# A change to a kernel

A Trainium2 kernel in raw Bass. Each change is traced through the code before it is run; then its result is given, and at the end why.

## The inputs

The reference program's inputs, by name, type and shape:

~~~text
x: float32 [16, 512, 128]
adj: float32 [512, 512]
L0_gnn_node_vec1: float32 [512, 10]
L0_gnn_node_vec2: float32 [10, 512]
L0_gnn_W: float32 [896, 128]
L0_gnn_b: float32 [128]
L1_gnn_W1: float32 [256, 128]
L1_gnn_b1: float32 [256]
L1_gnn_g1: float32 [256]
L1_gnn_be1: float32 [256]
L1_gnn_W2: float32 [128, 256]
L1_gnn_b2: float32 [128]
L1_gnn_g2: float32 [128]
L1_gnn_be2: float32 [128]
L2_gnn_Wg0: float32 [128, 128]
L2_gnn_bg0: float32 [128]
L2_gnn_Wg1: float32 [128, 128]
L2_gnn_bg1: float32 [128]
L2_gnn_Wih: float32 [4, 512, 128]
L2_gnn_Whh: float32 [4, 512, 128]
L2_gnn_bih: float32 [4, 512]
L2_gnn_bhh: float32 [4, 512]
L3_gnn_alpha_train: float32 [512]
L3_gnn_w: float32 [128, 128]
L3_gnn_d: float32 [128]
L3_gnn_fc_in_w: float32 [128, 128]
L3_gnn_fc_in_b: float32 [128]
~~~

## The kernel

This version passes the check below. Parts that the changes do not touch are left out, as marked.

~~~python
from contextlib import ExitStack
from math import comb
import concourse.bass as bass
from concourse import mybir
F32 = mybir.dt.float32
F32R = mybir.dt.float32r
ALU = mybir.AluOpType
ACT = mybir.ActivationFunctionType
AX_X = mybir.AxisListType.X
P = 128
B = 16
N = 512
D = 128
NT = N // P
HID = 256
HT = HID // P
SKIPS = 4
GB = 2
G = B // GB
STEPS = 8
DT = 1.0 / STEPS
EPS = 1e-5
# ... lines 23 to 26 left out
def need(eng, sem, value):
    if isinstance(value, int) and value <= 0:
        return
    eng.wait_ge(sem, value)
class Chain:
    def __init__(self, eng, sem):
        self.eng, self.sem, self.base, self.n = eng, sem, 0, 0
    def link(self, ins):
        self.n += 1
        ins.then_inc(self.sem, 1)
        self.eng.wait_ge(self.sem, self.base + self.n)
def f32(ap):
    return ap.bitcast(F32)
def program(nc, x_t, adj_n, adj_t, nv1_t, nv2, l0_w, l0_b, w1_t, bn1, w2_t, bn2, wg, bg0, bg1,
            wih_t, whh_t, bih, bhh, alpha, l3_w_t, l3_d, fc_w, fc_b, eye, out):
    o2_dram = nc.dram_tensor("o2_spill", (B, P, N), F32, kind="Internal").ap()
    x1_dram = nc.dram_tensor("x1_spill", (B, P, N), F32, kind="Internal").ap()
    x2_dram = nc.dram_tensor("x2_spill", (B, P, N), F32, kind="Internal").ap()
    with ExitStack() as whole:
        def sem(name):
            return whole.enter_context(nc.semaphore(name))
        def sb(name, shape, dt=F32):
            return whole.enter_context(nc.sbuf_tensor(name, shape, dt))
        exponent = whole.enter_context(nc.sbuf_tensor("exponent", [P, 8], F32))
        psum = whole.enter_context(nc.psum_tensor("psum", [P, 8, 512], F32))
        banks = [psum[:, i, :] for i in range(8)]
        ident = whole.enter_context(nc.sbuf_tensor("ident", [P, P], F32))
        scale2 = whole.enter_context(nc.sbuf_tensor("scale2", [P, 1], F32))
        shift2 = whole.enter_context(nc.sbuf_tensor("shift2", [P, 1], F32))
# ... lines 56 to 67 left out
        xt, x1 = sb("xt", [P, 2, N]), sb("x1", [P, 2, NT, D])
# ... lines 69 to 71 left out
        first_half(nc, sem, psum, banks, ident, exponent, scale2, shift2, x_t, adj_n, adj_t, nv1_t, nv2, l0_w, l0_b,
                   w1_t, bn1, w2_t, bn2, eye, wg, wih_t, whh_t, bih, bhh, adj_h, adj_l, wih_h, wih_l, whh_h, whh_l,
                   wg_h, wg_l, gate_bias, row_sums, x1_dram, o2_dram, raw, xt, x1, small, small_in, steps)
        second_half(nc, sem, psum, wg_parts, banks, ident, exponent, scale2, shift2, adj_h, adj_l, wih_h, wih_l, whh_h, whh_l,
                    wg_h, wg_l, gate_bias, row_sums, x1_dram, o2_dram, x2_dram, raw, xt, x1, small, steps, out)
class Roots:
    def __init__(self, asked, rooted, exponent):
        self.asked, self.rooted, self.exponent, self.base, self.n = asked, rooted, exponent, 0, 0
    def ask(self, dve, ins):
        self.n += 1
        ins.then_inc(self.asked, 1)
        dve.wait_ge(self.rooted, self.base + self.n)
    def answer(self, nc, pool, ap):
        self.n += 1
        pool.wait_ge(self.asked, self.base + self.n)
        nc.gpsimd.tensor_tensor(ap, ap, self.exponent[:, 0:ap.shape[-1]], ALU.pow).then_inc(self.rooted, 1)
def moments(nc, chain, stats, mv, tiles):
    even, odd = stats[:, 0:tiles, 0:3], stats[:, 0:tiles, 3:6]
    nc.vector.tensor_tensor(mv[:, 0, :], even[:, :, 1], odd[:, :, 1], ALU.add)
    nc.vector.tensor_tensor(mv[:, 1, :], even[:, :, 1], odd[:, :, 1], ALU.subtract)
    chain.link(nc.vector.tensor_tensor(mv[:, 2, :], even[:, :, 2], odd[:, :, 2], ALU.add))
    nc.vector.tensor_scalar(mv[:, 0, :], mv[:, 0, :], -0.5, None, ALU.mult)
    nc.vector.tensor_scalar(mv[:, 2, :], mv[:, 2, :], 1.0 / D, EPS, ALU.mult, ALU.add)
    chain.link(nc.vector.scalar_tensor_tensor(out=mv[:, 1, :], in0=mv[:, 1, :], scalar=0.25, in1=mv[:, 1, :],
                                              op0=ALU.mult, op1=ALU.mult))
class Norm:
    def __init__(self, sb, name, tiles):
        self.tiles = tiles
        self.stats, self.mv = sb(name + "_stats", [P, tiles, 6]), sb(name + "_mv", [P, 3, tiles])
        self.rstd, self.shift = sb(name + "_rstd", [P, tiles]), sb(name + "_shift", [P, tiles])
PAIRED = B // 2
# ... lines 103 to 107 left out
def first_half(nc, sem, psum, banks, ident, exponent, scale2, shift2, x_t, adj_n, adj_t, nv1_t, nv2, l0_w, l0_b,
               w1_t, bn1, w2_t, bn2, eye, wg, wih_t, whh_t, bih, bhh, adj_h, adj_l, wih_h, wih_l, whh_h, whh_l,
               wg_h, wg_l, gate_bias, row_sums, x1_dram, o2_dram, raw, xt, x1, small, small_in, steps):
    RANK = nv2.shape[0]
    with ExitStack() as ctx:
        def sb(name, shape, dt=F32):
            return ctx.enter_context(nc.sbuf_tensor(name, shape, dt))
# ... lines 115 to 120 left out
        x1h, x1l = (shared[:, 1, 2 * i:2 * i + 2, :].rearrange("p i (t d) -> p i t d", d=D) for i in range(2))
        ahat_h, ahat_l = shared[:, 2, :, :], shared[:, 3, :, :]
        w1h, w1l = sb("w1h", [P, HID], F32R), sb("w1l", [P, HID], F32R)
        w2 = sb("w2", [P, HT, D])
# ... lines 125 to 127 left out
        bn1s, bn2s = sb("bn1s", [P, 3, HT]), sb("bn2s", [P, 3])
# ... lines 129 to 135 left out
        z = sb("z", [P, HT, B, N])
# ... lines 137 to 145 left out
        zstats = sb("zstats", [P, HT, B, 6])
        stats, mv = sb("stats", [P, 2 * NT, 6]), sb("mv", [P, 3, 2 * NT])
        rstd, shift = sb("rstd", [P, 2 * NT]), sb("shift", [P, 2 * NT])
        zmv, sc1, sh1 = sb("zmv", [P, HT, 2]), sb("sc1", [P, HT]), sb("sh1", [P, HT])
        o2 = xt
        ostats, omv = sb("ostats", [P, B, 6]), sb("omv", [P, 2])
# ... lines 152 to 156 left out
        asked, rooted = sem("asked"), sem("rooted")
# ... lines 158 to 169 left out
        shift_ready = sem("shift_ready")
        x1_ready, x1_hi, x1_lo, x1_stored = sem("x1_ready"), sem("x1_hi"), sem("x1_lo"), [sem("x1_stored0"), sem("x1_stored1")]
        agg_done, agg_hi, agg_lo = sem("agg_done"), sem("agg_hi"), sem("agg_lo")
        z_done, z_kept, z_counted = sem("z_done"), sem("z_kept"), sem("z_counted")
        bn1_ready = sem("bn1_ready")
        r_ready, row_summed = sem("r_ready"), sem("row_summed")
        o2_done, o2_kept, o2_counted, o2_stored = sem("o2_done"), sem("o2_kept"), sem("o2_counted"), [sem("o2_stored0"), sem("o2_stored1")]
        k_alpha, rates_ready, cols_ready, k_bc, rates_spread, an_ready, at_ready = (
            sem(k) for k in ("k_alpha", "rates_ready", "cols_ready", "k_bc", "rates_spread", "an_ready", "at_ready"))
        nat_hi, nat_lo, at_hi, sums_spread = sem("nat_hi"), sem("nat_lo"), sem("at_hi"), sem("sums_spread")
# ... lines 180 to 185 stand in the diff
                + [(wg_h[:], wg_l[:], wgs[:])])
        def kept_in(q):
            return range(2 * (q - 2), 2 * (q - 1)) if 2 <= q < PAIRED else range(0)
        def scaled_block(t, k):
            first = 3 * (t % 2)
            if k < 2:
                return psum[:, first + 2, :].rearrange("p (i k d) -> p i k d", i=2, k=2)[:, :, k, :]
# ... lines 193 to 196 left out
        def stores_before(b, par):
            return 8 * (b - par)
        def phase_a(slot):
            for q in range(PAIRED + 2):
                slot(q, q < PAIRED, q + 1 < PAIRED, 1 <= q <= PAIRED, q >= 2)
        @block.sync
        def _(sp):
# ... lines 204 to 208 left out
            for dst, src in ((w1raw, w1_t), (w2[:], w2_t), (bn1s[:], bn1), (bn2s[:], bn2), (wgs[:], wg), (bihs[:], bih), (bhhs[:], bhh)):
                sp.dma_start(dst, src).then_inc(c_rest, 16)
            def slot(q, now, more, one, two):
                if more:
# ... lines 213 to 219 left out
                if one and now:
                    for i in range(2):
                        sp.wait_ge(x1_ready, 2 * q - 1 + i)
                        sp.dma_start(x1_dram[2 * q - 2 + i], x1[:, i, :, :].rearrange("p t d -> p (t d)")).then_inc(x1_stored[i], 16)
# ... lines 224 to 228 left out
            def spill(b, par):
                sp.wait_ge(o2_kept, b + 1)
                sp.dma_start(o2_dram[b], o2[:, par, :]).then_inc(o2_stored[par], 16)
            sp.wait_ge(kept_lo, len(KEPT))
            sp.dma_start(logits, adj_n).then_inc(c_an, 16)
            for b in range(B - 2):
                spill(b, b % 2)
            for par in range(2):
                sp.wait_ge(x1_stored[par], 16 * (B // 2 - 1))
                sp.wait_ge(o2_stored[par], 16 * (B // 2 - 1))
# ... lines 239 to 241 left out
        def _(pool):
            roots = Roots(asked, rooted, exponent)
            nc.gpsimd.memset(exponent[:], -0.5).then_inc(exponent_ready, 1)
            pool.wait_ge(exponent_ready, 1)
            def split_x(q, i):
                pool.wait_ge(xt_hi, 2 * q + i + 1)
                nc.gpsimd.tensor_tensor(xtl[:, i, :], xt[:, i, :], f32(xth[:, i, :]), ALU.subtract).then_inc(xt_lo, 1)
# ... lines 249 to 252 left out
            def split_x1(q, i):
                pool.wait_ge(x1_hi, 2 * q + i + 1)
                nc.gpsimd.tensor_tensor(x1l[:, i, :, :], x1[:, i, :, :], f32(x1h[:, i, :, :]), ALU.subtract).then_inc(x1_lo, 1)
            def low_ahat(t):
                pool.wait_ge(ahat_hi, t + 1)
                nc.gpsimd.tensor_tensor(ahat_l[:, t, :], ahat[:, t, :], f32(ahat_h[:, t, :]), ALU.subtract).then_inc(ahat_lo, 1)
            def low_w1():
                pool.wait_ge(w1_hi, 1)
                nc.gpsimd.tensor_tensor(w1l[:], w1raw, f32(w1h[:]), ALU.subtract).then_inc(w1_lo, 1)
            def low_kept(n):
# ... lines 263 to 270 stand in the diff
                    if kept:
                        low_kept(kept[t])
                    if now:
                        add_bias(q, t)
                    if q == 1:
                        low_ahat(2 + t)
                    elif one and q < PAIRED:
                        split_x1(q - 1, t)
                if q == 0:
                    roots.answer(nc, pool, dinv[:])
                if now:
                    add_bias(q, 2)
                if more:
# ... lines 284 to 289 stand in the diff
                    split_x(q + 1, 1)
                if q == 0:
                    low_ahat(0)
# ... lines 293 to 301 stand in the diff
                split_x(0, i)
            pool.wait_ge(c_adjt, 16)
            for t in range(NT):
                ins = nc.gpsimd.tensor_tensor(diag[:, t, :], tile(adjt[:, t, :], t), ident[:], ALU.mult)
            ins.then_inc(diag_ready, 1)
            pool.wait_ge(bias_ready, 1)
            phase_a(slot)
# ... lines 309 to 312 left out
            def less_identity():
                pool.wait_ge(c_an, 16)
                pool.wait_ge(kept_lo, len(KEPT))
                for t in range(NT):
                    nc.gpsimd.tensor_tensor(tile(at[:, t, :], t), tile(at[:, t, :], t), ident[:], ALU.subtract)
                    ins = nc.gpsimd.tensor_tensor(tile(an[:, t, :], t), tile(an[:, t, :], t), ident[:], ALU.subtract)
                ins.then_inc(an_ready, 1)
                pool.wait_ge(an_ready, 1)
            def scale_t(t):
                pool.wait_ge(rates_spread, 1)
                nc.gpsimd.tensor_tensor(at[:, t, :], at[:, t, :], rates_bc, ALU.mult).then_inc(at_ready, 1)
            def low_t(t):
                pool.wait_ge(at_hi, t + 1)
                nc.gpsimd.tensor_tensor(at_l[:, t, :], at[:, t, :], f32(at_h[:, t, :]), ALU.subtract)
# ... lines 327 to 334 stand in the diff
            pool.wait_ge(rates_ready, 1)
            spread_diagonal(1, rates)
            less_identity()
            for t in range(NT):
                scale_t(t)
            pool.wait_ge(rates_spread, 2)
            nc.gpsimd.tensor_scalar(sums_bc, rows_bc[:], -1.0, None, ALU.add).then_inc(sums_spread, 1)
# ... lines 342 to 350 left out
            roots.answer(nc, pool, scale2[:])
        @block.scalar
        def _(act):
# ... lines 354 to 357 left out
            def split_x(q, i):
                act.wait_ge(xt_loaded[i], 16 * (q + 1))
                need(act, prod_done, NT * q)
                nc.scalar.copy(xth[:, i, :], xt[:, i, :]).then_inc(xt_hi, 1)
            def relu_logits(t):
                act.wait_ge(pe_setup, t + 1)
                nc.scalar.activation(logits[:, t, :], banks[4 + t][:], ACT.Relu).then_inc(logits_ready, 1)
# ... lines 365 to 391 left out
            for i in range(2):
                ins = nc.scalar.copy(bias_rows[:, i, :], tile(banks[3][:], 0))
# ... lines 394 to 398 left out
                nc.scalar.activation(mix[:, q % 2, :, t, :], scaled_block(t, 1), ACT.Identity,
                                     scale=coef[:, 0, t:t + 1]).then_inc(scaled, 1)
            def spread_dinv():
                act.wait_ge(rooted, 1)
                for t in range(NT):
                    ins = nc.scalar.activation(diag[:, t, :], ident[:], ACT.Identity, scale=dinv[:, t:t + 1])
# ... lines 405 to 411 stand in the diff
                    k = NT * i + t
                    ins = nc.scalar.activation(x1[:, i, t, :], mix[:, q % 2, i, t, :], ACT.Identity,
                                               scale=rstd[:, k:k + 1], bias=shift[:, k:k + 1])
# ... lines 415 to 421 stand in the diff
                act.wait_ge(agg_done, 2 * q + i + 1)
                need(act, z_done, HT * (2 * q - 1 + i))
                nc.scalar.copy(aggh[:, i, :], AGG[i][:]).then_inc(agg_hi, 1)
            def keep_z(q, i):
                b = 2 * q + i
                for h in range(HT):
                    act.wait_ge(z_done, HT * b + h + 1)
                    if b == B - 1:
                        act.wait_ge(z_counted, B)
# ... lines 431 to 440 left out
            def split_kept(n):
                if n == NT:
                    act.wait_ge(c_again, 32)
                high, low, whole = KEPT[n]
                nc.scalar.copy(high, whole).then_inc(kept_hi, 1)
            def slot(q, now, more, one, two):
                if now:
                    scale_first(q, 0)
# ... lines 449 to 455 stand in the diff
                    sum_columns((2, 3))
                if q == 1:
# ... lines 458 to 466 stand in the diff
                    norm(q - 1, 1, range(NT))
                if now:
                    scale_first(q, 2)
                if two:
                    keep_z(q - 2, 1)
                if one and now:
                    split_x1(q - 1, 1)
                if now:
# ... lines 475 to 477 left out
                if more:
# ... lines 479 to 486 left out
                for n in kept_in(q):
# ... lines 488 to 492 left out
            act.wait_ge(kept_lo, len(KEPT))
            act.wait_ge(c_small, 16 * len(small))
            nc.scalar.activation(small["alphas"][:], small["alphas"][:], ACT.Sigmoid).then_inc(k_alpha, 1)
            act.wait_ge(bn1_ready, 1)
            def relu(b):
                for h in range(HT):
                    nc.scalar.activation(z[:, h, b, :], z[:, h, b, :], ACT.Relu,
                                         bias=sh1[:, h:h + 1], scale=sc1[:, h:h + 1]).then_inc(r_ready, 1)
            def keep_spread(v):
                act.wait_ge(k_bc, v + 1)
                if v == 0:
                    nc.scalar.copy(rows_bc[:], banks[2][:]).then_inc(rates_spread, 1)
                else:
                    nc.scalar.copy(rates_bc, banks[3][:]).then_inc(rates_spread, 1)
# ... lines 507 to 515 left out
            for b in range(B):
# ... lines 517 to 520 left out
        def _(dve):
            chain = Chain(dve, dve1)
            roots = Roots(asked, rooted, exponent)
# ... lines 524 to 528 left out
            def logits_max(t):
                dve.wait_ge(logits_ready, t + 1)
                chain.link(nc.vector.reduce_max(smax[:, 0, t:t + 1], logits[:, t, :], AX_X))
# ... lines 532 to 534 left out
            nc.vector.tensor_tensor(wmix_l[:], wmix, f32(wmix_h[:]), ALU.subtract).then_inc(weights_ready, 1)
# ... lines 536 to 539 left out
            chain.link(nc.vector.reduce_sum(coef[:, 0, 0:NT - 1], adjn[:, 0:NT - 1, :], AX_X))
# ... lines 541 to 544 left out
            chain.link(nc.vector.reciprocal(smax[:, 3, :], smax[:, 2, :]))
            chain.link(nc.vector.tensor_tensor(coef[:, 2, :], smax[:, 2, :], smax[:, 3, :], ALU.mult))
            chain.link(nc.vector.tensor_tensor(coef[:, 3, :], coef[:, 2, :], coef[:, 2, :], ALU.mult))
            def ask_dinv():
# ... lines 549 to 551 left out
                chain.link(nc.vector.tensor_tensor(deg[:, 2, :], coef[:, 0, :], deg[:, 0, :], ALU.add))
                chain.link(nc.vector.tensor_tensor(deg[:, 3, :], deg[:, 2, :], deg[:, 1, :], ALU.subtract))
                nc.vector.tensor_scalar(dinv[:], deg[:, 3, :], 1.0, None, ALU.add).then_inc(asked, 1)
            def scale_ahat(tiles):
                dve.wait_ge(dinv_spread, 1)
                dve.wait_ge(pe_setup, NT + 1)
                for t in tiles:
                    nc.vector.scalar_tensor_tensor(out=ahat[:, t, :], in0=adjt[:, t, :], scalar=dinv[:, t:t + 1],
                                                   in1=banks[7][:], op0=ALU.mult, op1=ALU.mult).then_inc(ahat_scaled, 1)
# ... lines 561 to 564 left out
            def combine(q, t):
                m = mix[:, q % 2, :, t, :]
                dve.wait_ge(scaled, NT * q + t + 1)
                for k in (2, 3, 4):
                    chain.link(nc.vector.scalar_tensor_tensor(out=m, in0=scaled_block(t, k), scalar=coef[:, k - 1, t:t + 1],
                                                              in1=m, op0=ALU.mult, op1=ALU.add))
                nc.vector.tensor_tensor(m, m, scaled_block(t, 0), ALU.add).then_inc(mixed, 1)
            def count_z(q, i):
                b = 2 * q + i
                for h in range(HT):
                    if b == B - 1:
                        dve.wait_ge(z_done, HT * b + h + 1)
                        ins = nc.vector.bn_stats(zstats[:, h, b, :], z_banks(q, i)[h][:])
                    else:
                        dve.wait_ge(z_kept, HT * b + h + 1)
                        ins = nc.vector.bn_stats(zstats[:, h, b, :], z[:, h, b, :])
                ins.then_inc(z_counted, 1)
            def count_mix(q, tiles):
                for t in tiles:
                    dve.wait_ge(biased, NT * q + t + 1)
                    for i in range(2):
                        ins = nc.vector.bn_stats(stats[:, NT * i + t, :], mix[:, q % 2, i, t, :])
                return ins
            def low_agg(q, i):
# ... lines 589 to 606 stand in the diff
                    combine(q, 1)
                if q == 0:
# ... lines 609 to 618 stand in the diff
                    combine(q, 2)
                if q == 1:
                    low_x1(0, 1)
                if now:
                    count_mix(q, (0, 1))
                    combine(q, 3)
                    count_mix(q, (2,))
# ... lines 626 to 629 left out
                if now:
                    need(dve, x1_ready, 2 * q)
                    chain.link(count_mix(q, (NT - 1,)))
                    moments(nc, chain, stats, mv, 2 * NT)
                    nc.vector.tensor_tensor(rstd[:], mv[:, 1, :], mv[:, 2, :], ALU.add).then_inc(asked, 1)
                if q == 0:
                    scale_ahat((2, 3))
                if two:
                    count_z(q - 2, 1)
# ... lines 639 to 661 stand in the diff
                                               op0=ALU.mult, op1=ALU.subtract).then_inc(nat_lo, 1)
            for b in range(B):
# ... lines 664 to 679 stand in the diff
        @block.tensor
        def _(pe):
            def keep_busy(times, bank):
                operand = wmix_h[:].rearrange("p k d -> p (k d)")
                for _ in range(times):
                    pe.matmul(banks[bank][:], wmix_h[:, 0, :], operand[:, 0:N], start=True, stop=True)
            pe.wait_ge(ones_ready, 1)
            for _ in range(4):
                pe.matmul(tile(banks[0][:], 0), ones[:], ones[:], start=True, stop=True)
            pe.wait_ge(c_nv, 32)
            for t in range(NT):
                pe.matmul(banks[4 + t][:], tile(nv1s, t), nv2s, start=True, stop=True).then_inc(pe_setup, 1)
            pe.wait_ge(c_w, 48)
            pe.matmul(tile(banks[3][:], 0), ones[0:1, :], bias0[:], start=True, stop=True).then_inc(bias_spread, 1)
            pe.wait_ge(weights_ready, 1)
            def products(q, t):
# ... lines 696 to 698 left out
                need(pe, mixed, NT * q + t - 1)
# ... lines 700 to 706 left out
            def hidden(q, i):
                if q >= PAIRED - 2:
                    pe.wait_ge(agg_lo, 2 * q + i + 1)
                    pe.wait_ge(mixed, NT * PAIRED)
                    pe.wait_ge(z_kept, HT * (2 * (q - 1) + i + 1))
                elif i == 0:
                    pe.wait_ge(agg_lo, 2 * q + 2)
                else:
                    pe.wait_ge(z_kept, HT * (2 * q + 1))
                for h in range(HT):
                    matmul3(pe, z_banks(q, i)[h][:], (tile(w1h[:], h), tile(w1l[:], h)), (aggh[:, i, :], aggl[:, i, :]),
                            True, True).then_inc(z_done, 1)
            def aggregate(q, i):
                pe.wait_ge(x1_lo, 2 * q + i + 1)
                if q < PAIRED - 1:
                    need(pe, z_kept, HT * 2 * q)
                else:
                    pe.wait_ge(agg_lo, 2 * q - 1 + i)
                for t in range(NT):
                    if q == 0 and i == 0:
                        pe.wait_ge(ahat_lo, t + 1)
                    mm = matmul3(pe, AGG[i][:], (x1h[:, i, t, :], x1l[:, i, t, :]), (ahat_h[:, t, :], ahat_l[:, t, :]),
                                 t == 0, t == NT - 1)
                mm.then_inc(agg_done, 1)
            def slot(q, now, more, one, two):
                if now:
# ... lines 733 to 736 left out
                if now:
                    products(q, 1)
                if q == 2:
                    pe.wait_ge(w1_lo, 1)
                if two:
                    hidden(q - 2, 0)
                if q == 1:
                    keep_busy(12, 6)
                if now:
# ... lines 746 to 753 stand in the diff
                    keep_busy(8, 7)
                    pe.wait_ge(dinv_spread, 1)
                    for t in range(NT):
                        mm = pe.matmul(tile(banks[7][:], t), ones[:], diag[:, t, :], start=True, stop=True)
                    mm.then_inc(pe_setup, 1)
                    keep_busy(8, 6)
                if one:
                    for i in range(2):
# ... lines 762 to 772 stand in the diff
                pe.matmul(banks[2 + v][:], ones[:], diags[v].rearrange("p t d -> p (t d)"), start=True, stop=True).then_inc(k_bc, 1)
            pe.wait_ge(z_kept, HT * B)
# ... lines 775 to 781 stand in the diff
BABY = 3
POWERS = [1, 2, 3]
KS = STEPS + 1
ROWS = 2 * BABY
def second_half(nc, sem, psum, wg_parts, banks, ident, exponent, scale2, shift2, adj_h, adj_l, wih_h, wih_l, whh_h, whh_l,
                wg_h, wg_l, gate_bias, row_sums, x1_dram, o2_dram, x2_dram, raw, o2_pair, x1_pair, small, steps, out):
    with ExitStack() as ctx:
        def sb(name, shape, dt=F32):
            return ctx.enter_context(nc.sbuf_tensor(name, shape, dt))
# ... lines 791 to 797 left out
        o2 = [o2_pair[:, (B - 1 - j) % 2, :] for j in range(GB)]
        x2 = [x1_pair[:, (B - 1 - j) % 2, :, :] for j in range(GB)]
# ... lines 800 to 811 left out
        with ExitStack() as early:
            def scratch(name, shape, dt=F32):
                return early.enter_context(nc.sbuf_tensor(name, shape, dt))
# ... lines 815 to 823 left out
        whole = raw[:].rearrange("p a t n -> p (a t n)")
        x3, y, z1 = (whole[:, i * NT * GB * D:(i + 1) * NT * GB * D] for i in range(3))
        x3 = x3.rearrange("p (j t d) -> p j t d", j=GB, t=NT)
        y, z1 = (ap.rearrange("p (t j d) -> p t j d", t=NT, j=GB) for ap in (y, z1))
        y_and_z1 = whole[:, NT * GB * D:3 * NT * GB * D].rearrange("p (k t j d) -> p t j k d", k=2, t=NT, j=GB)
# ... lines 829 to 841 left out
        def whole_state(g, j):
            return whole[:, (NT * GB + j * NT) * D:(NT * GB + (j + 1) * NT) * D] if g == 0 else gate[3 * j][:]
        def wide_first(n):
            return 2 * n if at_start(n) else 4
        def wide_tile(n, t):
            return banks[wide_first(n) + t // 2][:, (t % 2) * 2 * D:(t % 2 + 1) * 2 * D]
# ... lines 848 to 852 left out
        def product_banks(g, j):
            if isinstance(g, int) and g == G - 1:
                return banks[0:2] if j == 1 else banks[2:4]
# ... lines 856 to 899 left out
        FB = banks[4:6]
        UB = banks[6:8]
        HB = [banks[GATE_BANK[1]], FB[0]]
# ... lines 903 to 909 left out
        def halves(ap, half):
# ... lines 911 to 970 left out
        FILL_POOL = [[], ["x3split_0", "turn_0"], ["norm_0", "outsum", "x3sum_1"], [], [], ["x3split_1", "turn_1"], ["norm_1"], [], [], [],
                     ["whole", "x3first"]]
        FILL_SP = [["prep_1"], [], ["norm_0"], ["out_0"], ["ahead_0"], [], ["norm_1"], ["out_1"], ["x3load"], [], []]
        LSTM_NAMES = ("evens_h", "evens_l", "rest_h", "rest_l", "hturn", "whole", "x3load", "x3add", "x3first", "x3early")
        L3_NAMES = ("x3sum", "x3norm", "x3split", "x3low", "x3t", "power1a", "power1b", "power1", "power2", "coefs0",
                    "coefs1", "inner", "innersum", "innerlow", "hlate")
        FRONT_NAMES = ("prep", "turn", "norm", "gather0", "gather1", "weight0", "weight1", "input")
# ... lines 978 to 983 left out
        LAST_POOL = FILL_POOL[:10] + [["whole", "x3early_0", "x3early_1"]]
# ... lines 985 to 999 left out
        START_DVE = ["columns", "turn_0", "turn_1", "weff", "conv_bias", "first_0", "row_sum", "first_1", "gather0_0", "gather0_1", "weight0_0", "weight0_1",
# ... lines 1001 to 1013 left out
        ONCE_POOL = [[], ["turn_0"], ["norm_0"], [], [], ["turn_1"], ["norm_1"], [], [], [], ["whole", "x3first"]]
# ... lines 1015 to 1062 left out
        def _(sp):
            def backwards(n):
                return n * -1 + (B - 1)
            def prep(g, j):
# ... lines 1067 to 1069 left out
                sp.dma_start(o2[j], o2_dram[b]).then_inc(front_loaded[j], 16)
# ... lines 1071 to 1073 left out
            def norm(g, j):
                n = GB * g + j
                sp.wait_ge(x2_ready, n + 1)
                sp.dma_start(x2_dram[n], flat(x2[j])).then_inc(x2_stored[j], 16)
# ... lines 1078 to 1081 left out
            def out_half(g, half):
                tiles = slice(2 * half, 2 * half + 2)
# ... lines 1084 to 1098 left out
            run(None, {"prep": prep, "ahead": prep, "norm": norm, "out": out_piece, "outhalf": out_half, "x3load": x3load},
# ... lines 1100 to 1103 left out
        def _(pool):
            chain = Chain(pool, s["pool_links"])
            def root(norm, asked, shifted, count, tiles=None):
                pool.wait_ge(asked, count)
                tiles = tiles or slice(0, norm.tiles)
                even, odd = norm.stats[:, tiles, 0:3], norm.stats[:, tiles, 3:6]
                mean, gap, var = (norm.mv[:, i, tiles] for i in range(3))
                rstd = norm.rstd[:, tiles]
                nc.gpsimd.tensor_tensor(mean, even[:, :, 1], odd[:, :, 1], ALU.add)
                nc.gpsimd.tensor_tensor(gap, even[:, :, 1], odd[:, :, 1], ALU.subtract)
                chain.link(nc.gpsimd.tensor_tensor(var, even[:, :, 2], odd[:, :, 2], ALU.add))
                nc.gpsimd.tensor_scalar(mean, mean, -0.5, None, ALU.mult)
                nc.gpsimd.tensor_scalar(gap, gap, 0.5, None, ALU.mult)
                chain.link(nc.gpsimd.tensor_scalar(var, var, 1.0 / D, EPS, ALU.mult, ALU.add))
                chain.link(nc.gpsimd.tensor_tensor(gap, gap, gap, ALU.mult))
                chain.link(nc.gpsimd.tensor_tensor(rstd, gap, var, ALU.add))
                chain.link(nc.gpsimd.tensor_tensor(rstd, rstd, exponent[:, 0:rstd.shape[-1]], ALU.pow))
                nc.gpsimd.tensor_tensor(norm.shift[:, tiles], mean, rstd, ALU.mult).then_inc(shifted, 1)
            def power_of(norm, asked, shifted, count, tiles=None):
                pool.wait_ge(asked, count)
                tiles = tiles or slice(0, norm.tiles)
                rstd = norm.rstd[:, tiles]
                chain.link(nc.gpsimd.tensor_tensor(rstd, rstd, exponent[:, 0:rstd.shape[-1]], ALU.pow))
                nc.gpsimd.tensor_tensor(norm.shift[:, tiles], norm.mv[:, 0, tiles], rstd, ALU.mult).then_inc(shifted, 1)
            def turn(g, j):
                (power_of if g == 0 else root)(x2_norm[j], x2_asked, x2_shift, GB * g + j + 1)
            def norm(g, j):
                n = GB * g + j
                pool.wait_ge(x2_hi, n + 1)
                high, low = nodes(n)
                nc.gpsimd.tensor_tensor(low[:], x2[j], f32(high[:]), ALU.subtract).then_inc(x2_lo, 1)
            def x3sum(g, j):
                (power_of if g == G - 1 else root)(x3_norm[j], x3_asked, x3_shift, GB * g + j + 1)
            def x3split(g, j):
# ... lines 1138 to 1140 left out
                nc.gpsimd.tensor_tensor(low[:], x3[:, j, :, :], f32(high[:]), ALU.subtract).then_inc(x3_lo, 1)
# ... lines 1142 to 1148 left out
            def outsum(g, half=None):
                if half is None:
                    root(out_norm, out_asked, out_shift, g + 1)
                else:
                    power_of(out_norm, out_asked, out_shift, g + (2 - half), slice(2 * GB * half, 2 * GB * (half + 1)))
# ... lines 1154 to 1156 left out
            def split_e():
                pool.wait_ge(e_hi, 1)
                nc.gpsimd.tensor_tensor(e_l[:], e[:], f32(e_h[:]), ALU.subtract).then_inc(constants_ready, 1)
            run(None, {"split_e": split_e, "turn": turn, "norm": norm, "x3sum": x3sum, "x3first": lambda g: x3sum(g, 0), "x3early": x3sum, "x3split": x3split, "outsum": outsum,
                       "whole": whole_h, "clear": clear}, START_POOL, ONCE_POOL, NEXT_POOL, FILL_POOL, LAST_POOL, TAIL_POOL)
        @block.scalar
        def _(act):
            def cell_step(g, c):
                p, t, j, nw, n, before, first = shape_of(c)
                gate = buffers(c)
                need(act, cell_ready, CELLS * g + c)
                for i, q in enumerate(gates_of(c)):
# ... lines 1169 to 1171 left out
                    elif q != 0:
                        need(act, state_ready, CELLS * g + c)
                    nc.scalar.activation(gate[q][:, 0:n], banks[GATE_BANK[q]][:, 0:n], ACT.Tanh if q == 2 else ACT.Sigmoid,
# ... lines 1175 to 1197 left out
            def apply(norm, tiles, first=0):
                for t, ap in enumerate(tiles, first):
                    ins = nc.scalar.activation(ap, ap, ACT.Identity, scale=norm.rstd[:, t:t + 1], bias=norm.shift[:, t:t + 1])
                return ins
            def prep(g, j):
# ... lines 1203 to 1207 left out
                nc.scalar.activation(o2[j], o2[j], ACT.Identity, scale=scale2[:, 0:1], bias=shift2[:, 0:1]).then_inc(normed2, 1)
            def norm(g, j):
                n = GB * g + j
                act.wait_ge(x2_shift, n + 1)
                apply(x2_norm[j], [x2[j][:, t, :] for t in range(NT)]).then_inc(x2_ready, 1)
                act.wait_ge(x2_ready, n + 1)
                if not at_start(n):
                    act.wait_ge(gathered, 2 * n)
                nc.scalar.copy(nodes(n)[0][:], x2[j]).then_inc(x2_hi, 1)
# ... lines 1217 to 1226 left out
            def x3split(g, j):
                n = GB * g + j
                act.wait_ge(x3_ready, n + 1)
                if not at_end(g, j):
                    need(act, power_done[1 - j], BABY * (g + j))
                nc.scalar.copy(x3_parts(g, j)[0][:], x3[:, j, :, :]).then_inc(x3_hi, 1)
            def x3t(g, j):
                act.wait_ge(power_done[j], BABY * g + 1)
                if not at_end(g, j):
                    need(act, coef_done, NT * (GB * g + j))
# ... lines 1237 to 1246 left out
            def inner(g, half):
                need(act, giant_done, 2 * g)
                act.wait_ge(inner_summed, 2 * g + half + 1)
                nc.scalar.copy(halves(vh, half), halves(z1, half)).then_inc(inner_hi, 1)
# ... lines 1251 to 1289 left out
        def _(dve):
            chain = Chain(dve, links)
            def cell_step(g, c):
# ... lines 1293 to 1306 left out
                if t < p - 1:
                    nc.vector.tensor_tensor(st_h[:, 0:n], o[:, 0:n], tc[:, 0:n], ALU.mult).then_inc(state_hi, 1)
                    chain.link(nc.vector.tensor_tensor(whole_h[:, 0:n], o[:, 0:n], tc[:, 0:n], ALU.mult))
                    nc.vector.tensor_tensor(st_l[:, 0:n], whole_h[:, 0:n], f32(st_h[:, 0:n]), ALU.subtract).then_inc(state_ready, 1)
# ... lines 1311 to 1313 left out
                for (a, _), (b, dst_h) in zip(outputs(c, o, in1_h, in2_h), outputs(c, tc, in1_h, in2_h)):
                    ins = nc.vector.tensor_tensor(dst_h, a, b, ALU.mult)
                ins.then_inc(state_hi, 1)
                chain.link(nc.vector.tensor_tensor(whole_h[:, 0:n], o[:, 0:n], tc[:, 0:n], ALU.mult))
                for (a, dst_l), (_, dst_h) in zip(outputs(c, whole_h, in1_l, in2_l), outputs(c, whole_h, in1_h, in2_h)):
                    ins = nc.vector.tensor_tensor(dst_l, a, f32(dst_h), ALU.subtract)
                ins.then_inc(state_ready, 1)
            def stats_of(norm, tiles, asked, first=0):
                for i, ap in enumerate(tiles, first):
                    ins = nc.vector.bn_stats(norm.stats[:, i, :], ap)
                ins.then_inc(asked, 1)
            def spread_of(norm, tiles, asked, first=0):
# ... lines 1326 to 1328 left out
                columns = slice(first, first + len(tiles))
# ... lines 1330 to 1337 left out
                nc.vector.tensor_tensor(norm.rstd[:, columns], gap, var, ALU.add).then_inc(asked, 1)
# ... lines 1339 to 1345 left out
            def gather(g, j, conv):
# ... lines 1347 to 1349 left out
                nc.vector.tensor_tensor(low, FB[j][:], f32(high), ALU.subtract).then_inc(gat_lo, 1)
            def weight0(g, j):
# ... lines 1352 to 1359 left out
                nc.vector.scalar_tensor_tensor(out=flat(low[:]), in0=pre[:, j, :], scalar=0.0, in1=f32(flat(high[:])),
                                               op0=ALU.max, op1=ALU.subtract).then_inc(h1_lo, 1)
# ... lines 1362 to 1371 left out
            def x3t(g, j):
                dve.wait_ge(power_hi[j], BABY * g + 1)
                high, low = powers(g, j)
                nc.vector.tensor_tensor(low[0], product_banks(g, j)[j][:], f32(high[0]), ALU.subtract).then_inc(power_lo[j], 1)
            def power(g, j, k):
                dve.wait_ge(power_hi[j], BABY * g + k + 1)
                high, low = powers(g, j)
                nc.vector.tensor_tensor(low[k], product_banks(g, j)[(j + k) % 2][:], f32(high[k]), ALU.subtract).then_inc(power_lo[j], 1)
            def coefs(g, j, half):
# ... lines 1381 to 1384 left out
                for t in (2 * half, 2 * half + 1):
# ... lines 1386 to 1389 left out
                    nc.vector.tensor_tensor(gl[:, t, j, :], bank[:, 2 * D:3 * D], f32(gh[:, t, j, :]),
                                            ALU.subtract).then_inc(coef_lo, 1)
            def inner_sum(g, half):
                dve.wait_ge(coef_lo, NT * GB * (g + 1))
                dve.wait_ge(inner_done, 2 * g + half + 1)
                nc.vector.tensor_tensor(halves(z1, half), halves(z1, half), UB[half][:], ALU.add).then_inc(inner_summed, 1)
            def inner_low(g, half):
                dve.wait_ge(inner_hi, 2 * g + half + 1)
                nc.vector.tensor_tensor(halves(vl, half), halves(z1, half), f32(halves(vh, half)),
                                        ALU.subtract).then_inc(inner_lo, 1)
            def ysum(g, half):
                dve.wait_ge(giant_done, 2 * g + (2 - half))
                nc.vector.tensor_tensor(halves(y, half), halves(y, half), UB[half][:], ALU.add).then_inc(y_summed, 1)
            def x3low(g, j):
# ... lines 1404 to 1406 left out
                nc.vector.tensor_tensor(low[:], x3[:, j, :, :], f32(high[:]), ALU.subtract).then_inc(x3_lo, 1)
# ... lines 1408 to 1419 left out
            def layer_input(g, j):
                dve.wait_ge(h_hi, GB * g + j + 1)
                nc.vector.scalar_tensor_tensor(out=whole_rows(in1_l)[:, j, :], in0=pre[:, j, :], scalar=0.0, in1=f32(whole_rows(in1_h)[:, j, :]),
                                               op0=ALU.max, op1=ALU.subtract).then_inc(h_ready, 1)
# ... lines 1424 to 1433 left out
            def low(k, t):
                dve.wait_ge(p_hi, NT * k + t + 1)
                nc.vector.tensor_tensor(pow_l[k + 1][:, t, :], product_bank(k, t)[:], f32(pow_h[k + 1][:, t, :]),
                                        ALU.subtract).then_inc(p_lo, 1)
            def columns():
# ... lines 1439 to 1445 left out
            def row_sum():
# ... lines 1447 to 1455 left out
                nc.vector.tensor_tensor(vpad_l[:], vpad[:], f32(vpad_h[:]), ALU.subtract).then_inc(v_kept, 1)
# ... lines 1457 to 1480 left out
            def mix(j):
# ... lines 1482 to 1484 left out
                for k in range(STEPS - j):
                    ek = e[:, k % BABY, k // BABY, :]
                    factor = DT * comb(j + k, k) + (1.0 if j == 0 and k == 0 else 0.0)
                    ins = nc.vector.scalar_tensor_tensor(out=ek, in0=bp[:, j, :], scalar=factor, in1=ek,
# ... lines 1489 to 1509 left out
        def _(pe):
# ... lines 1511 to 1662 left out
            def weff():
                pe.wait_ge(lws_ready, 1)
                pe.matmul(tile(banks[0][:], 0), lws[:], lw[:], start=True, stop=True).then_inc(weff_done, 1)
# ... lines 1666 to 1773 left out
~~~

## The check

Each version is built for the chip and then run in the instruction-level simulator with its race detector on. The run must end, and the outputs must be finite and agree with the reference within bounds. A version can fail by a data race, a semaphore race, a deadlock, NaN or inf, wrong values, a read of memory that it has not written, or a refusal by the build. The simulator fills memory that was never written with NaN and refuses most reads of bytes that still belong to an earlier tile.

## Change 1, to the kernel above

~~~diff
--- before.py
+++ after.py
@@ -180,6 +180,8 @@
         AGG = banks[6:8]
         def z_banks(q, i):
             return banks[6:8] if q < PAIRED - 2 else banks[2 * i:2 * i + 2]
+        def o2_bank(b):
+            return banks[(0, 1, 5, 6)[b % 4]]
         KEPT = ([(adj_h[:, t, :], adj_l[:, t, :], adjt[:, t, :]) for t in range(NT)]
                 + [(wih_h[:, k, :], wih_l[:, k, :], adjn[:, k, :]) for k in range(SKIPS)]
                 + [(whh_h[:, k, :], whh_l[:, k, :], logits[:, k, :]) for k in range(SKIPS - 1)]
@@ -263,8 +265,13 @@
                 high, low, whole = KEPT[n]
                 pool.wait_ge(kept_hi, n + 1)
                 nc.gpsimd.tensor_tensor(low, whole, f32(high), ALU.subtract).then_inc(kept_lo, 1)
+            def root_of(batches, count):
+                columns = slice(NT * batches[0], NT * (batches[-1] + 1))
+                nc.gpsimd.tensor_tensor(rstd[:, columns], rstd[:, columns], exponent[:, 0:NT * len(batches)], ALU.pow).then_inc(rooted, 1)
+                pool.wait_ge(rooted, count)
+                nc.gpsimd.tensor_tensor(shift[:, columns], mv[:, 0, columns], rstd[:, columns], ALU.mult).then_inc(shift_ready, 1)
             def slot(q, now, more, one, two):
-                kept = kept_in(q - 1)
+                kept = kept_in(q - 1) if q < PAIRED else range(0)
                 if q == 1:
                     low_ahat(1)
                 for t in range(2):
@@ -284,6 +291,8 @@
                     split_x(q + 1, 0)
                 if q == 1:
                     split_x(q + 1, 1)
+                if q == PAIRED - 1:
+                    low_kept(len(KEPT) - 1)
                 if now:
                     add_bias(q, 3)
                 if more and q != 1:
@@ -293,9 +302,13 @@
                 if q == 1:
                     low_w1()
                 if now:
-                    roots.answer(nc, pool, rstd[:])
-                    pool.wait_ge(rooted, q + 2)
-                    nc.gpsimd.tensor_tensor(shift[:], mv[:, 0, :], rstd[:], ALU.mult).then_inc(shift_ready, 1)
+                    roots.n += 1
+                    pool.wait_ge(asked, roots.n)
+                    if more:
+                        root_of((0, 1), q + 2)
+                    else:
+                        root_of((0,), q + 2)
+                        root_of((1,), q + 3)
                 if q == PAIRED:
                     nc.gpsimd.tensor_tensor(gate_bias[:], bihs[:], bhhs[:], ALU.add)
             for i in range(2):
@@ -327,8 +340,9 @@
             def weigh_n(t):
                 pool.wait_ge(nat_lo, t + 1)
                 nc.gpsimd.tensor_tensor(an[:, t, :], an[:, t, :], sums_bc, ALU.mult)
-            pool.wait_ge(x1_ready, B)
+            pool.wait_ge(x1_lo, B)
             spread_diagonal(0, row_sums)
+            low_kept(len(KEPT) - 2)
             roots.answer(nc, pool, sc1[:])
             pool.wait_ge(k_alpha, 1)
             nc.gpsimd.tensor_scalar(rates[:], small["alphas"][:], DT * 0.5, None, ALU.mult).then_inc(rates_ready, 1)
@@ -405,7 +419,7 @@
                 ins.then_inc(dinv_spread, 1)
             def norm(q, i, tiles):
                 if 0 in tiles:
-                    act.wait_ge(shift_ready, q + 1)
+                    act.wait_ge(shift_ready, q + 1 if q < PAIRED - 1 else q + 2)
                     need(act, x1_stored[i], 16 * q)
                     need(act, x1_lo, 2 * q - 1 + i)
                 for t in tiles:
@@ -415,7 +429,7 @@
                 if NT - 1 in tiles:
                     ins.then_inc(x1_ready, 1)
             def split_x1(q, i):
-                act.wait_ge(x1_ready, B if q == PAIRED - 1 else 2 * q + i + 1)
+                act.wait_ge(x1_ready, 2 * q + i + 1)
                 need(act, agg_done, 2 * q - 1 + i)
                 nc.scalar.copy(x1h[:, i, :, :], x1[:, i, :, :]).then_inc(x1_hi, 1)
             def split_agg(q, i):
@@ -449,7 +463,7 @@
                 if q == 0:
                     sum_columns((0, 1))
                 if one and q > 1:
-                    norm(q - 1, 0, range(NT))
+                    norm(q - 1, 0 if now else 1, range(NT))
                 if now:
                     scale_first(q, 1)
                 if q == 0:
@@ -458,9 +472,7 @@
                     norm(0, 0, range(NT))
                     split_ahat((2, 3))
                 if one:
-                    split_x1(q - 1, 0)
-                if q == PAIRED:
-                    split_x1(q - 1, 1)
+                    split_x1(q - 1, 0 if now else 1)
                 if two:
                     keep_z(q - 2, 0)
                 if one and now:
@@ -589,18 +601,28 @@
                 dve.wait_ge(agg_hi, 2 * q + i + 1)
                 nc.vector.tensor_tensor(aggl[:, i, :], AGG[i][:], f32(aggh[:, i, :]), ALU.subtract).then_inc(agg_lo, 1)
             def norm_last():
-                q, i = PAIRED - 1, 1
+                q, i = PAIRED - 1, 0
                 dve.wait_ge(shift_ready, q + 1)
                 dve.wait_ge(x1_stored[i], 16 * q)
-                dve.wait_ge(x1_lo, 2 * q)
+                dve.wait_ge(x1_lo, 2 * q - 1)
                 for t in range(NT):
                     k = NT * i + t
                     ins = nc.vector.tensor_scalar(x1[:, i, t, :], mix[:, q % 2, i, t, :], rstd[:, k:k + 1], shift[:, k:k + 1],
                                                   ALU.mult, ALU.add)
                 ins.then_inc(x1_ready, 1)
+                dve.wait_ge(x1_ready, 2 * q + 1)
+                dve.wait_ge(agg_done, 2 * q - 1)
+                chain.link(nc.vector.tensor_copy(x1h[:, i, :, :], x1[:, i, :, :]))
+                nc.vector.tensor_tensor(x1l[:, i, :, :], x1[:, i, :, :], f32(x1h[:, i, :, :]), ALU.subtract).then_inc(x1_lo, 1)
             def low_x1(q, i):
-                dve.wait_ge(x1_hi, 2 * q + i + 1)
+                dve.wait_ge(x1_hi, 2 * q + i + 1 if q < PAIRED - 1 else B - 1)
                 nc.vector.tensor_tensor(x1l[:, i, :, :], x1[:, i, :, :], f32(x1h[:, i, :, :]), ALU.subtract).then_inc(x1_lo, 1)
+            def gather_stats(each, whole, n):
+                chain.link(nc.vector.bn_aggr(whole, each[:, 0:n, :].rearrange("p b s -> p (b s)")))
+                halves = each[:, n - 1, :].rearrange("p (e s) -> p e s", s=3)
+                nc.vector.tensor_copy(halves[:, :, 1], whole[:, 0:1].broadcast_to([P, 2]))
+                nc.vector.memset(halves[:, :, 0], n * N / 2.0)
+                chain.link(nc.vector.tensor_scalar(halves[:, :, 2], whole[:, 1:2].broadcast_to([P, 2]), n * N / 2.0, None, ALU.mult))
             def slot(q, now, more, one, two):
                 if now:
                     combine(q, 0)
@@ -609,10 +631,12 @@
                     ask_dinv()
                 if q == PAIRED:
                     norm_last()
-                    for i in range(2):
-                        low_x1(PAIRED - 1, i)
+                    low_x1(PAIRED - 1, 1)
                 if two:
                     count_z(q - 2, 0)
+                if q == PAIRED:
+                    for h in range(HT):
+                        gather_stats(zstats[:, h, :, :], zmv[:, h, :], 2 * q - 3)
                 if q == 1:
                     low_x1(0, 0)
                 if now:
@@ -639,23 +663,24 @@
                 if one:
                     low_agg(q - 1, 1)
             phase_a(slot)
-            roots.base, roots.n = PAIRED + 1, 0
             dve.wait_ge(z_counted, B)
             for h in range(HT):
-                ins = nc.vector.bn_aggr(zmv[:, h, :], zstats[:, h, :, :].rearrange("p b s -> p (b s)"))
+                ins = nc.vector.bn_aggr(zmv[:, h, :], zstats[:, h, B - 4:B, :].rearrange("p b s -> p (b s)"))
             chain.link(ins)
-            nc.vector.tensor_tensor(sh1[:], zmv[:, :, 0], bn1s[:, 0, :], ALU.add)
-            roots.ask(dve, nc.vector.tensor_scalar(sc1[:], zmv[:, :, 1], EPS, None, ALU.add))
-            nc.vector.tensor_tensor(sh1[:], bn1s[:, 0, :], sh1[:], ALU.subtract)
+            nc.vector.tensor_scalar(sc1[:], zmv[:, :, 1], EPS, None, ALU.add).then_inc(asked, 1)
+            chain.link(nc.vector.tensor_tensor(sh1[:], zmv[:, :, 0], bn1s[:, 0, :], ALU.add))
+            chain.link(nc.vector.tensor_tensor(sh1[:], bn1s[:, 0, :], sh1[:], ALU.subtract))
+            dve.wait_ge(rooted, PAIRED + 3)
             chain.link(nc.vector.tensor_tensor(sc1[:], sc1[:], bn1s[:, 1, :], ALU.mult))
-            chain.link(nc.vector.tensor_tensor(sh1[:], sh1[:], sc1[:], ALU.mult))
-            nc.vector.tensor_tensor(sh1[:], sh1[:], bn1s[:, 2, :], ALU.add).then_inc(bn1_ready, 1)
+            for h in range(HT):
+                ins = nc.vector.tensor_scalar(sh1[:, h:h + 1], sh1[:, h:h + 1], sc1[:, h:h + 1], bn1s[:, 2, h:h + 1], ALU.mult, ALU.add)
+            ins.then_inc(bn1_ready, 1)
             def keep_o2(b, par):
                 dve.wait_ge(o2_done, b + 1)
                 need(dve, o2_stored[par], stores_before(b, par))
                 if b < B - 1:
-                    nc.vector.tensor_copy(o2[:, par, :], banks[par][:]).then_inc(o2_kept, 1)
-                nc.vector.bn_stats(ostats[:, b, :], banks[par][:]).then_inc(o2_counted, 1)
+                    nc.vector.tensor_copy(o2[:, par, :], o2_bank(b)[:]).then_inc(o2_kept, 1)
+                nc.vector.bn_stats(ostats[:, b, :], o2_bank(b)[:]).then_inc(o2_counted, 1)
             def low_n(t):
                 dve.wait_ge(nat_hi, t + 1)
                 nc.vector.scalar_tensor_tensor(out=nat_l[:, t, :], in0=an[:, t, :], scalar=rates[:, t:t + 1], in1=f32(nat_h[:, t, :]),
@@ -664,16 +689,18 @@
                 keep_o2(b, b % 2)
                 if b in (5, 7, 9, 11):
                     low_n((b - 5) // 2)
+                if b == B - 4:
+                    dve.wait_ge(o2_counted, b + 1)
+                    gather_stats(ostats, omv[:], b + 1)
             dve.wait_ge(o2_counted, B)
-            chain.link(nc.vector.bn_aggr(omv[:], ostats[:].rearrange("p b s -> p (b s)")))
-            nc.vector.tensor_tensor(shift2[:], omv[:, 0:1], bn2s[:, 0:1], ALU.add)
+            chain.link(nc.vector.bn_aggr(omv[:], ostats[:, B - 4:B, :].rearrange("p b s -> p (b s)")))
             nc.vector.tensor_scalar(scale2[:], omv[:, 1:2], EPS, None, ALU.add).then_inc(asked, 1)
-            nc.vector.tensor_copy(o2[:, (B - 1) % 2, :], banks[(B - 1) % 2][:]).then_inc(o2_kept, 1)
-            dve.wait_ge(rooted, PAIRED + 3)
-            nc.vector.tensor_tensor(shift2[:], bn2s[:, 0:1], shift2[:], ALU.subtract)
+            chain.link(nc.vector.tensor_tensor(shift2[:], omv[:, 0:1], bn2s[:, 0:1], ALU.add))
+            chain.link(nc.vector.tensor_tensor(shift2[:], bn2s[:, 0:1], shift2[:], ALU.subtract))
+            nc.vector.tensor_copy(o2[:, (B - 1) % 2, :], o2_bank(B - 1)[:]).then_inc(o2_kept, 1)
+            dve.wait_ge(rooted, PAIRED + 4)
             chain.link(nc.vector.tensor_tensor(scale2[:], scale2[:], bn2s[:, 1:2], ALU.mult))
-            chain.link(nc.vector.tensor_tensor(shift2[:], shift2[:], scale2[:], ALU.mult))
-            chain.link(nc.vector.tensor_tensor(shift2[:], shift2[:], bn2s[:, 2:3], ALU.add))
+            chain.link(nc.vector.tensor_scalar(shift2[:], shift2[:], scale2[:, 0:1], bn2s[:, 2:3], ALU.mult, ALU.add))
             dve.wait_ge(o2_kept, B)
             last = o2[:, (B - 1) % 2, :]
             nc.vector.tensor_scalar(last, last, scale2[:, 0:1], shift2[:, 0:1], ALU.mult, ALU.add)
@@ -746,8 +773,6 @@
                     products(q, 2)
                 if two:
                     hidden(q - 2, 1)
-                if q == PAIRED:
-                    keep_busy(4, 4)
                 if now:
                     products(q, 3)
                 if q == 0:
@@ -762,11 +787,11 @@
                         aggregate(q - 1, i)
             phase_a(slot)
             keep_busy(12, 4)
-            def second(b, par):
-                need(pe, o2_counted, b - 1)
+            def second(b):
+                need(pe, o2_counted, b - 3)
                 for h in range(HT):
                     pe.wait_ge(r_ready, HT * b + h + 1)
-                    mm = pe.matmul(banks[par][:], w2[:, h, :], z[:, h, b, :], start=(h == 0), stop=(h == HT - 1))
+                    mm = pe.matmul(o2_bank(b)[:], w2[:, h, :], z[:, h, b, :], start=(h == 0), stop=(h == HT - 1))
                 mm.then_inc(o2_done, 1)
             def spread_column(v):
                 pe.wait_ge(cols_ready, v + 1)
@@ -775,7 +800,7 @@
             pe.wait_ge(z_counted, B)
             spread_column(0)
             for b in range(B):
-                second(b, b % 2)
+                second(b)
                 if b == 1:
                     spread_column(1)
             keep_busy(12, 4)
~~~

### Trace

1. Inventory, in diff order.
 - `o2_bank(b)`: PSUM banks 0, 1, 5, 6 by `b % 4`.
 - Pool: `root_of` on column slices of `rstd`/`shift` (`rooted`, `shift_ready`). `kept_in(q - 1)` stops at q = 8, `low_kept(11)` moves to slot 7, and `low_kept(10)` goes after the phase. The wait before `spread_diagonal(0, ...)` becomes `x1_lo` ≥ 16.
 - ACT: `norm` waits `shift_ready` 9 for the last pair. It now normalises i = 1 there, and `split_x1(7, 1)` waits `x1_ready` 16.
 - DVE: `norm_last` takes i = 0 and also writes `x1h`/`x1l`. `low_x1(7, 1)` waits `x1_hi` 15. `gather_stats` folds `zstats` and `ostats`. The bn1 and bn2 arithmetic is reordered, and `keep_o2` uses `o2_bank`.
 - PE: one `keep_busy(4, 4)` is removed, and `second(b)` waits `o2_counted` b - 3.

2. `rooted` and `asked` counts. `rooted` gets 1 for `dinv`, 2..8 for q = 0..6, then 9 and 10 for q = 7 (calls with `q + 2` = 9 and `q + 3` = 10). `sc1` makes 11 = `PAIRED + 3` and `scale2` makes 12 = `PAIRED + 4`. `asked` goes 1 (`dinv`), 2..9 (`rstd`), 10 (`sc1`), 11 (`scale2`), and `roots.n += 1` keeps Pool on those numbers. `shift_ready` is 1..7, then 8 and 9. ACT waits 9 for i = 1 (columns 4..7), DVE waits 8 for i = 0 (columns 0..3). All agree.

3. `low_kept`. `kept_in(q)` for q = 2..7 covers n = 0..11. Pool now does 0..9 in slots 3..7, 11 in slot 7 and 10 later. Every printed wait on `kept_lo` is for `len(KEPT)`, so the swapped order is harmless. Can slot 7 deadlock? Pool waits `kept_hi` 12 before `add_bias(7, 3)`. That work needs `agg_done` 12 (PE, from `x1_lo` 11 and 12, which Pool gave in slot 6) and products 0..3 (need `mixed` 30). DVE's `combine(7, 3)` needs `biased` 30, which Pool gave before `low_kept`. No printed line ahead of ACT's copies needs `biased` 32. Lines 475-486 are partly left out, so this closes only on the printed ones.

4. `x1_lo` order. Can DVE's new increment in `norm_last` come before Pool's 14 and release `aggregate(6, 1)` wrongly? DVE waits `shift_ready` 8. Pool gives that in slot 7 after `split_x1(6, 0)` and `split_x1(6, 1)`, and the Trainium skill's PSUM page calls the GpSimd queue strict FIFO. The Q7 cores are not a barrier between them, but an instruction's completion needs all eight. Hence 14 precedes 8. DVE's two increments, 15 then 16, are on one engine. Closed.

5. `x1_ready`. Increments 1..14 come from ACT. The last two are `ins.then_inc(x1_ready, 1)` on DVE (pair 7, i = 0) and the same on ACT (pair 7, i = 1). DVE then executes `dve.wait_ge(x1_ready, 2 * q + 1)`, which is 15, and reads `x1[:, 0]` in `nc.vector.tensor_copy(x1h[:, i, :, :], x1[:, i, :, :])`. Which increment makes 15?
 - DVE's `tensor_scalar` loop starts after `shift_ready` 8, `x1_stored[0]` 112 and `x1_lo` 13.
 - ACT's `norm(7, 1)` starts after `shift_ready` 9, `x1_stored[1]` 112 and `x1_lo` 14.
 - `shift_ready` 9 comes from Pool's second `root_of`, which waits only `rooted` 10. Nothing there depends on DVE having finished `norm_last`. If DVE is delayed, for instance on `x1_stored[0]` or behind `combine` work, ACT's increment makes 15 first.
 Is there a later line that puts ACT behind DVE? ACT's wait for 16 follows its own increment, so it does not. The wait at 15 can be met by either engine's increment. When ACT's meets it, DVE may copy columns whose last `tensor_scalar` is still in flight; the Trainium skill's Vector engine page says a DRAIN does not make a same-engine read after write safe. The earlier code had both increments too, but its waiter asked for `B`, which needs both. This is a semaphore race.

6. ACT's `split_x1(7, 1)` waits 16, which needs both increments: determinate. `low_x1(7, 1)` waits `x1_hi` 15. ACT made 14 and then this one; DVE's own `x1h` copy does not count in `x1_hi`. `x1h[:, 0]` is free after `agg_done` 13 = `aggregate(6, 0)`. Closed.

7. `gather_stats` on `zstats`. In slot 8, `count_z(6, 0)` has b = 12 and issues `bn_stats` for h = 0, then for h = 1, the latter incrementing `z_counted` to 13. Directly after comes `bn_aggr` over `each[:, 0:13, :]` for h = 0, reading `zstats[:, 0, 12, :]`. Is there a wait between? The loop `for h in range(HT): gather_stats(zstats[:, h, :, :], zmv[:, h, :], 2 * q - 3)` has none; `z_counted` 13 is not waited for. The `ostats` use does have `dve.wait_ge(o2_counted, b + 1)`. For h = 1 the `chain.link` of the first `bn_aggr` stands between. The h = 0 read is thus an unsynchronised same-engine read after write. One DVE op stands between, which the Trainium skill reports as enough in its hardware measurement, but no semaphore orders the two. A second fault, a data race, later in the DVE stream than step 5.

8. `gather_stats` arithmetic. For z, n = 13: count 13·512/2 = 3328 in each half, mean copied, third entry var·3328. The final `bn_aggr` over 12..15 takes the summary plus three batches. For `ostats`, b = 12 and n = 13, the same. The numbers are right, and the three writes touch disjoint columns after a link.

9. bn1 tail: `sc1` raises `asked` to 10 and Pool roots it. DVE's two `sh1` steps are linked and do not touch `sc1`; `rooted` 11 precedes the multiply, and the link precedes its use as a pointer scalar. Both scalars are fp32. The bn2 tail has the same shape with 12. Closed.

10. Banks. `second(3)` writes bank 6, last used as `AGG[0]`. `r_ready` follows `bn1_ready`, and DVE gives that after its `low_agg(7, 0)` and `z_counted` 16. ACT's copy of `AGG[0]` precedes `agg_hi`, on which `low_agg` waited. `second(4)` reuses bank 0 after `o2_counted` 1. Banks 2 and 3 take the column spreads and bank 4 the busy matmuls, so no overlap. What the second half first does with bank 6 is left out.

11. Weighing. The counts, banks and statistics formulas hold. Two ordering faults remain. The first one met is DVE's wait for `x1_ready` 15, which either the DVE or the ACT increment can satisfy; that holds on every schedule because nothing orders the two. The missing wait before the z `bn_aggr` comes later in the same slot and would show as a data race if the first were not reported. The forecast is a failure by a semaphore race, with a data race as the next likely report.

Verdict before the run: it fails with a semaphore race (chance of passing: 10 in 100).

### Result

The version failed with a semaphore race.

~~~text
SemaphoreRace: DVE (I-1524) waits for semaphore $143 x1_ready >= 15, which can be met by DVE (I-1522) (incremented it to 15) and also by Activation (I-845) (incremented it to 16): on hardware the wait may pass after either.
~~~

## Trying a fix

Step 5 found this: DVE's wait for x1_ready 15 in norm_last can be met by its own increment (I-1522) or Activation's (I-845). The wait has to count both, so it becomes B. Step 7's missing z_counted wait before the fold is supplied too.

~~~diff
--- before.py
+++ after.py
@@ -611,5 +611,5 @@
                                                   ALU.mult, ALU.add)
                 ins.then_inc(x1_ready, 1)
-                dve.wait_ge(x1_ready, 2 * q + 1)
+                dve.wait_ge(x1_ready, B)
                 dve.wait_ge(agg_done, 2 * q - 1)
                 chain.link(nc.vector.tensor_copy(x1h[:, i, :, :], x1[:, i, :, :]))
@@ -636,4 +636,5 @@
                     count_z(q - 2, 0)
                 if q == PAIRED:
+                    dve.wait_ge(z_counted, 2 * q - 3)
                     for h in range(HT):
                         gather_stats(zstats[:, h, :, :], zmv[:, h, :], 2 * q - 3)
~~~

A wait for 16 needs both last increments. ACT's norm(7, 1) needs only shift_ready 9, x1_stored[1] 112 and x1_lo 14, none given by norm_last, so no cycle shows. z_counted 13 comes from DVE's preceding bn_stats and settles the fold. The main risk is a further fault in left-out lines, such as the moved low_kept or the new banks; the printed counts favour a pass. Chance of passing: 80 in 100.

The patched version passed the check.

The pass confirms that the two waits together satisfy the check; neither hunk was tested alone, and the patched version was not run on a chip. Waiting for `B` cures the race but adds more order than DVE needs: its copy of `x1[:, 0]` now also waits for ACT's `norm(7, 1)`, so that overlap is given up. A count that only DVE raises, as `Chain` supplies, would need no wait for ACT. The try's argument that no cycle shows lists only the waits of `norm(7, 1)` itself. Some of the ACT lines before it are left out, so it is the run that shows no deadlock there.

## Why change 1 failed

For a wait for at least a count, an uncounted increment is safe if it is ordered after the wait or after the increments counted. ACT's last one was ordered after neither; before the change, the printed waiters for the last pair asked for the full total.

On a chip the early pass may do harm: the copy can read the last `tensor_scalar`'s columns. The Trainium skill's Vector engine page measured stale columns for a copy of only a tile's tail. This copy takes four tiles and the last write covers the fourth, so that does not settle it; stale output was not run.

The trace in hindsight. Step 5 decided it. One detail there is false: DVE delayed "behind `combine` work". `combine(7, 3)` precedes the `rstd` add that raises `asked` to 9, and both pair 7 norms follow that, so no `combine` can delay DVE then. A delay on `x1_stored[0]` remains possible.

Step 7's missing wait is supplied in the patched version; whether the check would have reported it was not run. The pass supports the `low_kept` order in step 3 and the banks in step 10; both steps leaned partly on left-out lines.

To carry over. When two engines raise one semaphore, check every wait for at least a count that leaves out some of their increments: each one left out is safe if it is ordered after the wait or after the increments counted. Where it is ordered after neither, an engine that needs only its own result can wait on a semaphore that only it raises.
